# A change to a kernel

A Trainium2 kernel in raw Bass. Each change is traced through the code before it is run; then its result is given, and at the end why.

## The inputs

From the reference program:

~~~python
kernel_name = 'mk_gnn_ffn_d2_gnn_r16_cf9c41'
~~~

The reference program's inputs, by name, type and shape:

~~~text
x: float32 [625, 768]
src: int32 [10000]
dst: int32 [10000]
edge_type_34: int32 [10000]
L0_gnn_W1: float32 [768, 768]
L0_gnn_a_src1: float32 [8, 96]
L0_gnn_a_dst1: float32 [8, 96]
L0_gnn_b1: float32 [768]
L0_gnn_W2: float32 [768, 768]
L0_gnn_a_src2: float32 [1, 768]
L0_gnn_a_dst2: float32 [1, 768]
L0_gnn_b2: float32 [768]
L0_ffn_v_w: float32 [768]
L0_ffn_v_b: float32 []
L0_ffn_gate_w: float32 [768, 8]
L0_ffn_gate_b: float32 [8]
L0_ffn_w1: float32 [8, 768, 192]
L0_ffn_b1: float32 [8, 192]
L0_ffn_w2: float32 [8, 192, 768]
L0_ffn_b2: float32 [8, 768]
L0_ffn_out_w: float32 [2, 768]
L0_ffn_out_b: float32 [768]
L0_ffn_bk_scale: float32 [768]
L1_gnn_W_rel: float32 [34, 768, 768]
L1_gnn_W_root: float32 [768, 768]
L1_gnn_b_rgcn: float32 [768]
L1_gnn_W_gcn: float32 [768, 768]
L1_gnn_b_gcn: float32 [768]
L1_ffn_Wr: float32 [768, 8]
L1_ffn_w1: float32 [8, 768, 192]
L1_ffn_w3: float32 [8, 768, 192]
L1_ffn_w2: float32 [8, 192, 768]
L1_ffn_s1: float32 [768, 192]
L1_ffn_s3: float32 [768, 192]
L1_ffn_s2: float32 [192, 768]
~~~

## The kernel

This version passes the check below. Parts that the changes do not touch are left out, as marked.

~~~python
import concourse.bass as bass
from concourse import mybir
from contextlib import ExitStack, contextmanager
N, D = 625, 768
P = 125
T = N // P
K = D // 128
EDGES = 10000
EP = 125
ET = EDGES // EP
REL = 34
HEADS, HC = 8, D // 8
NE, F = 8, 192
# ... lines 14 to 16 left out
BC = 25
AHEAD = 8
RT = 2
MORE = -(-N // 128) - RT
# ... lines 21 to 27 stand in the diff
STAGES = [
    ("edges", [1, 1, 1, 1]), ("turn1", [2, 2, 1, 1]), ("mask", [2, 1, 1, 1]), ("ranks", [0, 1, 0, 0]),
    ("w1", [2, 1, 1, 1]), ("heads1", [HEADS] * 4),
# ... lines 31 to 41 stand in the diff
    _n = [a + b for a, b in zip(_n, _jobs)]
class Track:
    def __init__(self, eng, own):
        self.eng, self.own, self.n, self.extra = eng, own, 0, None
    def __call__(self, ins):
        ins.then_inc(self.own, 1)
        self.n += 1
        return ins
    def sync(self):
        self.eng.wait_ge(self.own, self.n if self.extra is None else self.n + self.extra)
    def do(self, ins):
        self(ins)
        self.sync()
    @contextmanager
    def turns(self, n, signals):
        start = self.n
        with self.eng.Fori(0, n) as i:
            self.extra = i * signals
            yield i
        assert self.n - start == signals, (self.n - start, signals)
        self.extra = None
        self.n = start + signals * n
def build(nc, x, src, dst, etype, w):
    f32, f32r, bf16 = mybir.dt.float32, mybir.dt.float32r, mybir.dt.bfloat16
    i32, u32, i16 = mybir.dt.int32, mybir.dt.uint32, mybir.dt.int16
    ALU, ACT, AX = mybir.AluOpType, mybir.ActivationFunctionType, mybir.AxisListType
    out = w["out"]
    z_dram = nc.dram_tensor("z_dram", [FIRST + MANY * 128, D], f32).ap()
    inv_dram = nc.dram_tensor("inv_dram", [REL * N, 1], f32).ap()
    zrow_dram = nc.dram_tensor("zrow_dram", [REL * N, 1], u32).ap()
    xn_dram = nc.dram_tensor("xn_dram", [N, D], f32).ap()
# ... lines 73 to 77 left out
    with ctx:
        def sb(name, shape, dt=f32, where=ctx):
            return where.enter_context(nc.sbuf_tensor(name, shape, dt))
        def sem(name):
            return ctx.enter_context(nc.semaphore(name))
        x_res = sb("x_res", [P, T, D])
        xn_all = sb("xn", [128, T, D])
# ... lines 85 to 100 left out
        dstf = sb("dstf", [EP, ET])
        zidx = sb("zidx", [EP, ET], u32)
# ... lines 103 to 110 stand in the diff
        node = sb("node", [128, RT])
        gate_sb = sb("gate_sb", [128, K, NE + 1])
# ... lines 113 to 116 left out
        PS = ctx.enter_context(nc.psum_tensor("PS", [128, 8 * BANK], f32))
        def slot(q):
            return PS[:, q * 2 * BANK:(q + 1) * 2 * BANK]
        full = [sem(f"slot{q}_full") for q in range(4)]
        free = [sem(f"slot{q}_free") for q in range(4)]
        act_step, dve_step, pool_step = sem("act_step"), sem("dve_step"), sem("pool_step")
# ... lines 123 to 143 left out
        split_hi, split_lo = sem("split_hi"), sem("split_lo")
        raw_loaded = [sem("raw_loaded0"), sem("raw_loaded1")]
        folded, fold_used, folds_begun = sem("folded"), sem("fold_used"), sem("folds_begun")
        pres_ready, pos_ready = sem("pres_ready"), sem("pos_ready")
        xn_stored, inlist_ready, rows_ready = sem("xn_stored"), sem("inlist_ready"), sem("rows_ready")
        x_gathered = [[sem(f"x_gathered{b}_{j}") for j in range(RT)] for b in range(2)]
# ... lines 150 to 159 stand in the diff
        h1_ready, xw_ready, xws_ready = sem("h1_ready"), sem("xw_ready"), sem("xws_ready")
        wa_ready, al_taken, weighted = sem("wa_ready"), sem("al_taken"), sem("weighted")
        earlier_ready = sem("earlier_ready")
        gathers_begun, maxima_begun = sem("gathers_begun"), sem("maxima_begun")
        out_stored = sem("out_stored")
        g = ExitStack()
        with g:
# ... lines 167 to 177 left out
            cidx = sb("cidx", [EP, 2, ET], u32, g)
            idxb = sb("idxb", [EP, 2, AHEAD], u32, g)
            evwb = sb("evwb", [EP, AHEAD], f32, g)
# ... lines 181 to 186 stand in the diff
            with ExitStack() as edges:
                tmp = [sb(f"tmp{b}", [128, D], f32, edges) for b in range(2)]
                iota34 = sb("iota34", [EP, REL], i16, edges)
                eint = sb("eint", [EP, 3, ET], i32, edges)
# ... lines 191 to 194 left out
                before = sb("before", [P, P], f32, edges)
            e1 = [sb(f"e1_{b}", [P, T, N], f32, g) for b in range(2)]
            e2 = [sb(f"e2_{b}", [P, T, N], f32, g) for b in range(2)]
# ... lines 198 to 230 left out
        with g:
            raw = sb("raw", [128, K, D], f32, g)
            whi = [sb(f"whi{b}", [128, K, D], f32r, g) for b in range(2)]
            wlo = [sb(f"wlo{b}", [128, K, D], f32r, g) for b in range(2)]
# ... lines 235 to 248 stand in the diff
            wgcn = sb("wgcn", [128, K, D], f32, g)
            rbrow = sb("rbrow", [1, D], f32, g)
            gbrow = sb("gbrow", [P, D], f32, g)
            hotf = [sb(f"hotf{b}", [EP, N], f32r, g) for b in range(2)]
            zg = [sb(f"zg{b}", [EP, D], f32, g) for b in range(4)]
            mhi = [sb(f"mhi{b}", [EP, D], f32r, g) for b in range(2)]
            mlo = [sb(f"mlo{b}", [EP, D], f32r, g) for b in range(2)]
            zib = [sb(f"zib{b}", [EP, 1], u32, g) for b in range(4)]
# ... lines 257 to 273 stand in the diff
        def _(sp):
            sp.dma_start(eint[:, 0, :], src.rearrange("(p j) -> p j", j=ET)).then_inc(ld_edges, 16)
# ... lines 276 to 290 left out
            sp.dma_start(inv_dram.rearrange("(t p r) o -> p t (r o)", p=P, r=REL), inv[:, :, :]).then_inc(inv_stored, 16)
            sp.dma_start(z_dram[FIRST:FIRST + FEW * 128, :], x[0:FEW * 128, :]).then_inc(z_begun, 16)
# ... lines 293 to 299 stand in the diff
                    sp.dma_start(z_dram[FIRST + n * 128:FIRST + n * 128 + rows, :], x[0:rows, :]).then_inc(z_begun, 16)
                sp.wait_ge(z_begun, 16 * -(-MANY // FEW))
                sp.sem_inc(z_filled, 1)
            with sp.Else():
# ... lines 304 to 323 left out
            wv = w["L1_gnn_W_rel"].rearrange("r (k p) n -> r p k n", p=128)
            KH = K // 2
            def load_raw(r, first):
                for half in range(2):
                    if not first:
                        sp.wait_ge(split_lo, r * 2 + half - 1)
                    sp.dma_start(raw[:, half * KH:(half + 1) * KH, :],
                                 wv[r, :, half * KH:(half + 1) * KH, :]).then_inc(raw_loaded[half], 16)
            load_raw(0, True)
            sp.wait_ge(xn_ready, 4 * T)
# ... lines 334 to 339 stand in the diff
            sp.dma_start(wgcn[:, :, :], w["L1_gnn_W_gcn"].rearrange("(k p) n -> p k n", p=128)).then_inc(ld_gcn, 16)
# ... lines 341 to 359 left out
        def _(pool):
# ... lines 361 to 389 left out
            with step.turns(ET // AHEAD, 3) as j:
                step.do(pool.tensor_copy(idxb[:, :, :], cidx[:, :, bass.ds(j * AHEAD, AHEAD)]))
                pool.sem_inc(gathers_begun, 1)
                for n in range(AHEAD):
                    pool.indirect_dma_start(evwb[:, n:n + 1], None, inv_dram,
                                            bass.IndirectOffsetOnAxis(ap=idxb[:, 0, n:n + 1], axis=0)).then_inc(evw_loaded, 16)
                    pool.indirect_dma_start(zidxb[:, n:n + 1], None, zrow_dram,
                                            bass.IndirectOffsetOnAxis(ap=idxb[:, 1, n:n + 1], axis=0)).then_inc(rows_loaded, 16)
                pool.wait_ge(evw_loaded, j * (16 * AHEAD) + 16 * AHEAD)
                step(pool.tensor_copy(evw[:, bass.ds(j * AHEAD, AHEAD)], evwb[:, :]))
                pool.wait_ge(rows_loaded, j * (16 * AHEAD) + 16 * AHEAD)
# ... lines 401 to 418 left out
            def gather_x(b, k):
                pool.wait_ge(rows_ready, 2 * k + b + 1)
                pool.sem_inc(gathers_begun, 1)
# ... lines 422 to 452 stand in the diff
                    for b in range(4):
                        pool.wait_ge(idx_used, j * 4 + b + 1)
# ... lines 455 to 461 stand in the diff
                gather_z(z_dram[0:FIRST + FEW * 128, :])
# ... lines 463 to 473 left out
        def _(act):
            step = Track(act, act_step)
            def evict(stage, q, k, dst_ap, src_ap, signal=None):
# ... lines 477 to 479 left out
                act.sem_inc(free[q], 1)
# ... lines 481 to 491 left out
            def product(stage, dst_of, signal):
                for t in range(T):
                    to = dst_of(t)
                    of = sides(t % 4)
# ... lines 496 to 520 left out
            def exps(b, h, k1, k2):
# ... lines 522 to 525 left out
                for t in range(T):
                    for q, to, bias in ((1, e1[b], hcol[b][:, t, 0:1]), (2, e2[b], rcol[b][:, t, 0:1])):
                        ins = act.activation(to[:, t, :].rearrange("p (t c) -> p t c", c=P), psT(q)[0:P, :, 0:P],
                                             ACT.Exp, bias=bias)
                        if t == T - 1:
                            step.do(ins)
                            act.sem_inc(free[q], 1)
# ... lines 533 to 559 left out
            act.sem_inc(free[1], 1)
            act.wait_ge(full[2], BEFORE["route1"][2] + 1)
            step.do(act.activation(b1T[:, :], slot(2)[:, 0:FK], ACT.Copy))
            act.sem_inc(free[2], 1)
            act.sem_inc(act_done, 1)
            def gelus(c, b, k):
                act.wait_ge(full[b], BEFORE["inner1"][b] + 1 + k)
                step.do(act.activation(hT[:, c, :], slot(b)[:, 0:N], ACT.Gelu_apprx_tanh, bias=b1T[:, c:c + 1]))
                act.sem_inc(free[b], 1)
# ... lines 569 to 572 left out
            turn("turn4")
# ... lines 574 to 620 stand in the diff
                        x_high(i + b, 1 - b, j)
# ... lines 622 to 633 stand in the diff
            for b in range(2):
# ... lines 635 to 641 stand in the diff
                step.extra = None
            assert step.n - start == A_STEPS, step.n - start
            step.n = start + A_STEPS * (REL // 2 - 2)
            for b in range(2):
                relation(REL // 2 - 1, b, b == 0, False)
# ... lines 647 to 652 stand in the diff
                act.wait_ge(hot_ready, i * 4 + z + 1)
                step.do(act.activation(mhi[b][:, :], zg[z][:, :], ACT.Copy, scale=gtmp[:, z:z + 1]))
# ... lines 655 to 663 left out
            for c in range(FK):
                act.wait_ge(full[0], BEFORE["inner2"][0] + 1 + c)
                step.do(act.activation(hT[:, c, :], slot(0)[:, 0:N], ACT.Silu))
                act.sem_inc(free[0], 1)
                act.sem_inc(act_done, 1)
            for c in range(2):
                act.wait_ge(full[0], BEFORE["shared"][0] + 1 + c)
                step.do(act.activation(hT[0:F // 2, FK + c, :], slot(0)[0:F // 2, 0:N], ACT.Silu))
                act.sem_inc(free[0], 1)
                act.sem_inc(act_done, 1)
        @block.vector
        def _(dve):
            step = Track(dve, dve_step)
            do = step.do
            def tt(o, a, b, op):
                return dve.tensor_tensor(o, a, b, op)
            def ts(o, a, s1, s2, op0, op1=None):
                return dve.tensor_scalar(o, a, s1, s2, op0) if op1 is None else dve.tensor_scalar(o, a, s1, s2, op0, op1)
            def free_slot(q):
                dve.sem_inc(free[q], 1)
# ... lines 684 to 705 left out
            def onehots(j, b, first):
# ... lines 707 to 710 left out
                dve.tensor_scalar(hot_dr[b][:, N:N + REL], iota34[:, :], ef[:, 2, bass.ds(j + b, 1)], None,
                                  ALU.is_equal).then_inc(onehots_ready, 1)
# ... lines 713 to 735 left out
            for t in range(T):
# ... lines 737 to 742 left out
                do(ts(negm[:, t, :].rearrange("p (t c) -> p t c", c=P), psT(t % 4)[0:P, :, 0:P], 0.0, t5[:, 6, t:t + 1],
                      ALU.is_equal, ALU.mult))
                free_slot(t % 4)
            dve.wait_ge(full[1], BEFORE["ranks"][1] + 1)
            do(dve.memset(pos[:, :, REL:REL + 1], 0.0))
# ... lines 748 to 770 stand in the diff
            do(tt(further[:, :, :], further[:, :, :], rel_row[:, 0, :].unsqueeze(1).broadcast_to([P, T, REL]), ALU.add))
            do(tt(further[:, :, :], further[:, :, :], pos[:, :, 0:REL], ALU.add))
            do(ts(zrow[:, :, :], further[:, :, :], 0.0, None, ALU.max))
# ... lines 774 to 843 left out
            def in_list(r, b):
# ... lines 845 to 848 left out
                dve.sem_inc(inlist_ready, 1)
            def rows(q, b):
                L = slot(q)[:, LIST:LIST + 2 * RT].rearrange("p (j c) -> p j c", c=2)
# ... lines 852 to 857 stand in the diff
            for b in range(2):
# ... lines 859 to 929 left out
            def spectral_steps():
# ... lines 931 to 985 left out
                for d in range(2):
                    X, Y = sol[:, d, 1:, :], sol[:, d, 0:BC, :]
# ... lines 988 to 1033 left out
            dve.sem_inc(layer_done, 1)
            norm(3, x_res)
# ... lines 1036 to 1074 stand in the diff
                if listed:
                    rows(0, b)
                if more:
                    free_slot(0)
                    w_low(i + b, 1 - b, 0, 1)
                if listed:
                    in_list(i * 2 + b + 3, 1 - b)
# ... lines 1082 to 1095 stand in the diff
                x_low(0, 0, j)
                free_slot(j)
            for b in range(2):
# ... lines 1099 to 1105 stand in the diff
                step.extra = None
            assert step.n - start == V_STEPS, step.n - start
# ... lines 1108 to 1113 stand in the diff
                if not first:
                    dve.wait_ge(msg_used, j + z - 1)
                step(dve.tensor_copy(gtmp[:, z:z + 1], evw[:, bass.ds(j + z, 1)]))
# ... lines 1117 to 1136 left out
            for q in range(4):
                dve.wait_ge(full[q], BEFORE["messages"][q] + 1)
# ... lines 1139 to 1211 left out
        def _(pe):
            def take(stage, q, k):
                n = k + BEFORE[stage][q]
                if not isinstance(n, int) or n > 0:
                    pe.wait_ge(free[q], n)
# ... lines 1217 to 1242 left out
            def turn(stage, source, ready):
                ready()
                for k in range(K):
# ... lines 1246 to 1248 left out
                    mm.then_inc(full[k % 4], 1)
            def product(stage, weights, turns_done, extra=None):
                pe.wait_ge(xT_ready, turns_done * K)
                for t in range(T):
# ... lines 1253 to 1262 left out
                    mm.then_inc(full[t % 4], 1)
            def spread(q, column):
# ... lines 1265 to 1267 left out
                mm.then_inc(full[q], 1)
            turn("turn1", xn, lambda: pe.wait_ge(xn_ready, T))
            pe.wait_ge(cnt_ready, 2)
            for i in range(T):
# ... lines 1272 to 1279 left out
                mm.then_inc(full[i % 4], 1)
# ... lines 1281 to 1289 left out
            mm.then_inc(full[1], 1)
# ... lines 1291 to 1302 left out
            def head_product(b, h):
# ... lines 1304 to 1309 left out
                mm.then_inc(full[3], 1)
# ... lines 1311 to 1321 left out
            def list_rows(q, hot, j0, n):
                for j in range(n):
                    for t in range(T):
                        mm = pe.matmul(slot(q)[:, LIST + 2 * j:LIST + 2 * j + 2], hot[:, t, (j0 + j) * 128:(j0 + j + 1) * 128],
                                       node_of[:, t, :], start=(t == 0), stop=(t == T - 1))
                return mm
            for b in range(2):
                pe.wait_ge(inlist_ready, b + 1)
                take("lists", b, 0)
                list_rows(b, inlist[b], 0, RT).then_inc(full[b], 1)
# ... lines 1332 to 1336 left out
            for i in range(T):
# ... lines 1338 to 1344 left out
                mm.then_inc(full[q], 1)
            turn("turn3", xn, lambda: pe.wait_ge(xn_ready, 3 * T))
            def logits(stage, weights, n, turns_done):
                pe.wait_ge(xT_ready, turns_done * K)
                take(stage, 0, 0)
                for t in range(T):
                    for k in range(K):
                        mm = pe.matmul(slot(0)[0:P, 16 * t:16 * t + n], xT[:, k, t * P:(t + 1) * P], weights[:, k, :],
                                       start=(k == 0), stop=(k == K - 1))
                mm.then_inc(full[0], 1)
# ... lines 1355 to 1358 left out
            for t in range(T):
                mm = pe.transpose(psT(1)[0:NE, t, 0:P], comb1[:, t, :], ident[0:P, 0:P])
            mm.then_inc(full[1], 1)
# ... lines 1362 to 1364 left out
            def inner(dst_ps, weights, c, rows=128):
                for k in range(K):
                    for o, n in ((0, BANK), (BANK, N - BANK)):
                        mm = pe.matmul(dst_ps[0:rows, o:o + n], weights[:, k, c * rows:(c + 1) * rows],
                                       xT[:, k, o:o + n], start=(k == 0), stop=(k == K - 1))
                return mm
            def weights_row(q, b, c):
                for t in range(T):
                    for o, p0, n in piece(0, t * P, P):
                        mm = pe.matmul(slot(q)[:, p0:p0 + n], combw[b][:, t, c * 128:(c + 1) * 128],
                                       ident[0:P, o:o + n], start=True, stop=True)
                mm.then_inc(full[q], 1)
# ... lines 1377 to 1388 left out
            def outer(stage, chunks, after):
                pe.wait_ge(ld_f2, 16 if stage == "outer1" else 48)
                for first, end in ((0, 4), (4, 5)):
                    for t in range(first, end):
                        take(stage, t % 4, t // 4)
                        for c, rows in chunks:
                            for s in range(2):
                                mm = pe.matmul(slot(t % 4)[0:P, s * BANK:s * BANK + HALF], hT[0:rows, c, t * P:(t + 1) * P],
                                               fw2[0:rows, c, s * HALF:(s + 1) * HALF], start=(c == 0),
                                               stop=(after is None and c == chunks[-1][0]))
                        if after is None:
                            mm.then_inc(full[t % 4], 1)
# ... lines 1401 to 1403 left out
            def spectral(t):
# ... lines 1405 to 1407 left out
                for s in range(2):
                    o = slot(t % 4)[0:P, s * BANK:s * BANK + HALF]
                    pe.matmul(o, combT[:, t * P:(t + 1) * P], b2r[:, s * HALF:(s + 1) * HALF], start=False, stop=False)
                    mm = pe.matmul(o, feats[:, t * P:(t + 1) * P], specw[:, s * HALF:(s + 1) * HALF],
                                   start=False, stop=True)
                mm.then_inc(full[t % 4], 1)
            pe.wait_ge(act_done, 1)
# ... lines 1415 to 1483 stand in the diff
                for part in (mhi[b], mlo[b]):
                    for i in range(T):
                        for o, c, m in piece(0, i * D, D):
                            mm = pe.matmul(PS[0:P, c:c + m], hotf[b][:, i * P:(i + 1) * P], part[:, o:o + m],
                                           start=start and part is mhi[b] and c % BANK == 0, stop=False, skip_group_check=True)
                mm.then_inc(msg_used, 1)
# ... lines 1490 to 1497 left out
            for i in range(T):
                for o, c, m in piece(0, i * D, D):
# ... lines 1500 to 1502 left out
                    mm = pe.matmul(PS[0:P, c:c + m], ones[0:1, 0:P], rbrow[:, o:o + m],
                                   start=False, stop=True, skip_group_check=True)
            mm.then_inc(full[0], 1)
            pe.wait_ge(full[0], BEFORE["messages"][0] + 1)
# ... lines 1507 to 1512 left out
            for i in range(T):
                take("gcn", i % 4, i // 4)
                for t in range(T):
                    for s in range(2):
                        mm = pe.matmul(slot(i % 4)[0:P, s * BANK:s * BANK + HALF], cnt[:, t, i * P:(i + 1) * P],
                                       xws[:, t, s * HALF:(s + 1) * HALF], start=(t == 0), stop=(t == T - 1))
                mm.then_inc(full[i % 4], 1)
# ... lines 1520 to 1597 left out
~~~

## The check

Each version is built for the chip and then run in the instruction-level simulator with its race detector on. The run must end, and the outputs must be finite and agree with the reference within bounds. A version can fail by a data race, a semaphore race, a deadlock, NaN or inf, wrong values, a read of memory that it has not written, or a refusal by the build. The simulator fills memory that was never written with NaN and refuses most reads of bytes that still belong to an earlier tile.

## Change 1, to the kernel above

~~~diff
--- before.py
+++ after.py
@@ -21,7 +21,7 @@
 LIST = 1000
 FIRST = REL * RT * 128
 FEW = 4
-MANY = -(-EDGES * MORE // ((RT + 1) * 128 + 1))
+MANY = -(-EDGES * MORE // ((RT + MORE - 1) * 128 + 1))
 HALF = D // 2
 BANK = 512
 EPS = 1e-5
@@ -31,11 +31,13 @@
     ("turn2", [2, 2, 1, 1]), ("lists", [1, 1, 0, 0]), ("w2", [2, 1, 1, 1]), ("heads2", [3, 1, 1, 3]),
     ("turn3", [2, 2, 1, 1]), ("route1", [1, 1, 1, 0]), ("inner1", [6, 6, 6, 6]),
     ("outer1", [2, 1, 1, 1]),
-    ("turn4", [2, 2, 1, 1]), ("relations", [REL + 2 * MORE * REL, REL, REL + MORE * REL, REL]),
+    ("turn4", [2, 2, 1, 1]), ("relations", [REL] * 4),
     ("messages", [1, 1, 1, 1]), ("turn5", [2, 2, 1, 1]), ("wgcn", [2, 1, 1, 1]), ("gcn", [2, 1, 1, 1]),
     ("turn6", [2, 2, 1, 1]), ("route2", [1, 0, 0, 0]),
     ("inner2", [12, 12, 12, 8]), ("shared", [2, 2, 0, 0]), ("outer2", [2, 1, 1, 1]),
 ]
+def at(i, b, per, more=0):
+    return i * (2 * per) + (b * per + more)
 BEFORE, _n = {}, [0, 0, 0, 0]
 for _name, _jobs in STAGES:
     BEFORE[_name] = list(_n)
@@ -103,8 +105,8 @@
         iota16 = sb("iota16", [P, T * 128], i16)
         pos = sb("pos", [P, T, REL + 1])
         poscol = sb("poscol", [P, T])
-        rel_n = sb("rel_n", [1, REL], i32)
-        ran_before = sb("ran_before", [1, REL + 1], i32)
+        more_n = sb("more_n", [1, 1], i32)
+        more_at = sb("more_at", [1, 2, MANY], i32)
         node_of = sb("node_of", [P, T, 2], bf16)
         inlist = [sb(f"inlist{b}", [P, T, RT * 128], bf16) for b in range(2)]
         xrow = sb("xrow", [128, 2, RT], u32)
@@ -150,10 +152,12 @@
         z_stored = [[sem(f"z_stored{b}_{j}") for j in range(RT)] for b in range(2)]
         xhi_ready, xlo_ready = sem("xhi_ready"), sem("xlo_ready")
         zrow_ready, zrow_stored, z_begun, z_filled = sem("zrow_ready"), sem("zrow_stored"), sem("z_begun"), sem("z_filled")
-        inlist_m_ready, rows_m_ready, x_m_gathered = sem("inlist_m_ready"), sem("rows_m_ready"), sem("x_m_gathered")
-        xhi_m_ready, xlo_m_ready = sem("xhi_m_ready"), sem("xlo_m_ready")
-        x_m_ready, z_m_stored, stores_begun = sem("x_m_ready"), sem("z_m_stored"), sem("stores_begun")
-        rows_loaded = sem("rows_loaded")
+        m_inlist, m_listed, m_rows, m_gathered = sem("m_inlist"), sem("m_listed"), sem("m_rows"), sem("m_gathered")
+        m_loaded = [sem("m_loaded0"), sem("m_loaded1")]
+        m_split_hi, m_split_lo, m_turned, m_xhi, m_xlo = sem("m_split_hi"), sem("m_split_lo"), sem("m_turned"), sem("m_xhi"), sem("m_xlo")
+        m_product, m_taken, m_stored, act_more, dve_more = sem("m_product"), sem("m_taken"), sem("m_stored"), sem("act_more"), sem("dve_more")
+        tiles_begun = sem("tiles_begun")
+        more_ready, stores_begun, rows_loaded = sem("more_ready"), sem("stores_begun"), sem("rows_loaded")
         gathered = [sem(f"gathered{b}") for b in range(4)]
         msg_hi, msg_ready, msg_used, hot_ready = sem("msg_hi"), sem("msg_ready"), sem("msg_used"), sem("hot_ready")
         ld_root, ld_gcn = sem("ld_root"), sem("ld_gcn")
@@ -181,6 +185,7 @@
             zidxb = sb("zidxb", [EP, AHEAD], u32, g)
             zrow = sb("zrow", [P, T, REL], u32, g)
             further = sb("further", [P, T, REL], f32, g)
+            smore = sb("smore", [1, 2, MANY], f32, g)
             ran = sb("ran", [P, 3, REL], f32, g)
             rel_row = sb("rel_row", [P, 3, REL], f32, g)
             inv = sb("inv", [P, T, REL], f32, g)
@@ -235,14 +240,7 @@
             xg = [[sb(f"xg{b}_{j}", [128, D], f32, g) for j in range(RT)] for b in range(2)]
             xhi = [[sb(f"xhi{b}_{j}", [128, K, 128], f32r, g) for j in range(RT)] for b in range(2)]
             xlo = [[sb(f"xlo{b}_{j}", [128, K, 128], f32r, g) for j in range(RT)] for b in range(2)]
-            xg_m = sb("xg_m", [128, D], f32, g)
-            xhi_m = sb("xhi_m", [128, K, 128], f32r, g)
-            xlo_m = sb("xlo_m", [128, K, 128], f32r, g)
-            inlist_m = sb("inlist_m", [P, T, 128], bf16, g)
-            row_m = sb("row_m", [128, 2], f32, g)
-            xrow_m = sb("xrow_m", [128, 1], u32, g)
         zb = [[xn_all[:, 2 * b + j, :] for j in range(RT)] for b in range(2)]
-        zb_m = xn_all[:, 4, :]
         g = ExitStack()
         with g:
             wroot = sb("wroot", [128, K, D], f32, g)
@@ -257,17 +255,11 @@
             h1 = sb("h1", [P, T, D], f32, g)
             xws = sb("xws", [P, T, D], f32, g)
             gtmp = sb("gtmp", [P, D], f32, g)
-        def beyond(eng, r, tile, skip):
-            n = eng.value_load(rel_n[0:1, bass.ds(r, 1)], min_val=0, max_val=N)
-            with eng.If(n > RT * 128):
-                tile(RT)
-                with eng.If(n > (RT + 1) * 128):
-                    for j in range(RT + 1, RT + MORE):
-                        tile(j)
-                with eng.Else():
-                    skip(MORE - 1)
-            with eng.Else():
-                skip(MORE)
+        def further_tiles(eng, tile):
+            total = eng.value_load(more_n[0:1, 0:1], min_val=0, max_val=MANY)
+            with eng.If(total > 0):
+                with eng.Fori(0, total) as m:
+                    tile(m)
         psT = lambda q: slot(q)[:, 0:T * 128].rearrange("p (t c) -> p t c", c=128)
         block = ctx.enter_context(nc.Block())
         @block.sync
@@ -293,7 +285,8 @@
             sp.wait_ge(z_begun, 16)
             sp.wait_ge(zrow_ready, 1)
             sp.dma_start(zrow_dram.rearrange("(t p r) o -> p t (r o)", p=P, r=REL), zrow[:, :, :]).then_inc(zrow_stored, 16)
-            total = sp.value_load(ran_before[0:1, REL:REL + 1], min_val=0, max_val=REL * MORE)
+            sp.wait_ge(more_ready, 1)
+            total = sp.value_load(more_n[0:1, 0:1], min_val=0, max_val=MANY)
             with sp.If(total > FEW):
                 for n in range(FEW, MANY, FEW):
                     rows = min(FEW, MANY - n) * 128
@@ -334,6 +327,16 @@
             sp.dma_start(xn_dram.rearrange("(t p) d -> p t d", p=P), xn).then_inc(xn_stored, 16)
             with sp.Fori(1, REL) as r:
                 load_raw(r, False)
+            sp.wait_ge(split_lo, 2 * REL)
+            sp.wait_ge(more_ready, 1)
+            sp.sem_inc(m_split_lo, 2)
+            def further_weights(m):
+                rel = sp.value_load(more_at[0:1, 0, bass.ds(m, 1)], min_val=0, max_val=REL - 1)
+                for half in range(2):
+                    sp.wait_ge(m_split_lo, m * 2 + half + 1)
+                    sp.dma_start(raw[:, half * KH:(half + 1) * KH, :],
+                                 wv[bass.ds(rel, 1), :, half * KH:(half + 1) * KH, :].rearrange("r p k n -> p (r k) n")).then_inc(m_loaded[half], 16)
+            further_tiles(sp, further_weights)
             sp.wait_ge(layer_done, 3)
             sp.dma_start(wroot[:, :, :], w["L1_gnn_W_root"].rearrange("(k p) n -> p k n", p=128)).then_inc(ld_root, 16)
             sp.dma_start(rbrow[:, :], w["L1_gnn_b_rgcn"].rearrange("(a d) -> a d", a=1)).then_inc(ld_root, 16)
@@ -422,31 +425,20 @@
                 for j in range(RT):
                     pool.indirect_dma_start(xg[b][j][:, :], None, xn_dram,
                                             bass.IndirectOffsetOnAxis(ap=xrow[:, b, j:j + 1], axis=0)).then_inc(x_gathered[b][j], 16)
-            def tile_m(r, j):
-                n = r * MORE + (j - RT) + 1
-                pool.wait_ge(rows_m_ready, n)
-                pool.sem_inc(gathers_begun, 1)
-                pool.indirect_dma_start(xg_m[:, :], None, xn_dram,
-                                        bass.IndirectOffsetOnAxis(ap=xrow_m[:, :], axis=0)).then_inc(x_m_gathered, 16)
-                ran = pool.value_load(ran_before[0:1, bass.ds(r, 1)], min_val=0, max_val=REL * MORE)
-                pool.wait_ge(x_m_gathered, ran * 16 + 16 * (j - RT + 1))
-                pool.sem_inc(x_m_ready, 1)
-            def skip_m(n):
-                pool.sem_inc(x_m_ready, n)
             pool.wait_ge(layer_done, 2)
             pool.wait_ge(xn_stored, 16)
-            pool.wait_ge(pos_ready, 1)
             gather_x(0, 0)
             gather_x(1, 0)
-            def relation(i, b, more):
-                if more:
-                    gather_x(b, i + 1)
-                beyond(pool, i * 2 + b, lambda j: tile_m(i * 2 + b, j), skip_m)
-            with pool.Fori(0, REL // 2 - 1) as i:
+            with pool.Fori(1, REL // 2) as i:
                 for b in range(2):
-                    relation(i, b, True)
-            for b in range(2):
-                relation(REL // 2 - 1, b, False)
+                    gather_x(b, i)
+            def further_gather(m):
+                pool.wait_ge(m_rows, m + 1)
+                pool.sem_inc(gathers_begun, 1)
+                pool.indirect_dma_start(xg[0][0][:, :], None, xn_dram,
+                                        bass.IndirectOffsetOnAxis(ap=xrow[:, 0, 0:1], axis=0)).then_inc(m_gathered, 16)
+            pool.wait_ge(more_ready, 1)
+            further_tiles(pool, further_gather)
             pool.wait_ge(layer_done, 3)
             def gather_z(z_rows):
                 with pool.Fori(0, ET // 4) as j:
@@ -455,7 +447,7 @@
                         pool.sem_inc(gathers_begun, 1)
                         pool.indirect_dma_start(zg[b][:, :], None, z_rows,
                                                 bass.IndirectOffsetOnAxis(ap=zib[b][:, :], axis=0)).then_inc(gathered[b], 16)
-            total = pool.value_load(ran_before[0:1, REL:REL + 1], min_val=0, max_val=REL * MORE)
+            total = pool.value_load(more_n[0:1, 0:1], min_val=0, max_val=MANY)
             with pool.If(total > FEW):
                 gather_z(z_dram)
             with pool.Else():
@@ -574,47 +566,25 @@
             KH = K // 2
             def w_high(i, b, *halves):
                 for half in halves:
-                    act.wait_ge(raw_loaded[half], (i * 2 + b) * 16 + 16)
+                    act.wait_ge(raw_loaded[half], at(i, b, 16, 16))
                     step.do(act.activation(whi[b][:, half * KH:(half + 1) * KH, :],
                                            raw[:, half * KH:(half + 1) * KH, :], ACT.Copy))
                     act.sem_inc(split_hi, 1)
             def columns_of(q):
                 return slot(q)[:, 0:K * 128].rearrange("p (k c) -> p k c", k=K)
             def x_high(i, b, j):
-                r = i * 2 + b
-                if j == 1 or isinstance(r, int) and r == 0:
-                    act.wait_ge(full[j], BEFORE["relations"][j] + 1 + r)
-                else:
-                    act.wait_ge(full[0], BEFORE["relations"][0] + 1 - 2 * MORE + r * (1 + 2 * MORE))
+                act.wait_ge(full[j], at(i, b, 1, BEFORE["relations"][j] + 1))
                 step.do(act.activation(xhi[b][j][:, :, :], columns_of(j), ACT.Copy))
                 act.sem_inc(xhi_ready, 1)
             def z_out(i, b, j, first):
-                r = i * 2 + b
-                act.wait_ge(full[2 + j], BEFORE["relations"][2 + j] + 1 + (r * (1 + MORE) if j == 0 else r))
+                act.wait_ge(full[2 + j], at(i, b, 1, BEFORE["relations"][2 + j] + 1))
                 if not first:
                     act.wait_ge(z_stored[b][j], i * 16)
                 step.do(act.activation(zb[b][j].rearrange("p (b c) -> p b c", b=2),
                                        slot(2 + j).rearrange("p (b c) -> p b c", c=BANK)[:, :, 0:HALF], ACT.Copy))
                 act.sem_inc(free[2 + j], 1)
                 act.sem_inc(stores_begun, 1)
-                act.dma_start(z_dram[bass.ds(r * (RT * 128) + j * 128, 128), :], zb[b][j]).then_inc(z_stored[b][j], 16)
-            def tile_m(r, j, turned):
-                n = r * MORE + (j - RT)
-                act.wait_ge(full[0], BEFORE["relations"][0] + 1 + turned + r * (1 + 2 * MORE) + 2 * (j - RT) + 2)
-                step.do(act.activation(xhi_m[:, :, :], columns_of(0), ACT.Copy))
-                act.sem_inc(xhi_m_ready, 1)
-                act.wait_ge(full[2], BEFORE["relations"][2] + r * (1 + MORE) + 1 + (j - RT) + 1)
-                step.do(act.activation(zb_m.rearrange("p (b c) -> p b c", b=2),
-                                       slot(2).rearrange("p (b c) -> p b c", c=BANK)[:, :, 0:HALF], ACT.Copy))
-                act.sem_inc(free[2], 1)
-                ran = act.value_load(ran_before[0:1, bass.ds(r, 1)], min_val=0, max_val=MANY - (j - RT + 1))
-                act.dma_start(z_dram[bass.ds(ran * 128 + (FIRST + (j - RT) * 128), 128), :], zb_m).then_inc(z_m_stored, 16)
-                act.wait_ge(z_m_stored, ran * 16 + 16 * (j - RT + 1))
-                act.sem_inc(stores_begun, 1)
-            def skip_m(n):
-                act.sem_inc(act_step, 2 * n)
-                act.sem_inc(xhi_m_ready, n)
-                act.sem_inc(free[2], n)
+                act.dma_start(z_dram[bass.ds(at(i, b, RT * 128, j * 128), 128), :], zb[b][j]).then_inc(z_stored[b][j], 16)
             def relation(i, b, more, first):
                 for j in range(RT):
                     if more:
@@ -622,12 +592,8 @@
                         if j == 0:
                             w_high(i + b, 1 - b, 0, 1)
                     z_out(i, b, j, first)
-                n = step.n
-                beyond(act, i * 2 + b, lambda j: tile_m(i * 2 + b, j, int(more)), skip_m)
-                assert step.n - n == 2 * MORE
             act.wait_ge(z_filled, 1)
             act.wait_ge(xn_stored, 16)
-            act.wait_ge(pos_ready, 1)
             w_high(0, 0, 0, 1)
             for j in range(RT):
                 x_high(0, 0, j)
@@ -635,7 +601,7 @@
                 relation(0, b, True, True)
             with act.Fori(1, REL // 2 - 1) as i:
                 start = step.n
-                A_STEPS = 2 * (2 + 2 * RT + 2 * MORE)
+                A_STEPS = 2 * (2 + 2 * RT)
                 step.extra = (i - 1) * A_STEPS
                 for b in range(2):
                     relation(i, b, True, False)
@@ -647,6 +613,27 @@
             for b in range(2):
                 for j in range(RT):
                     act.wait_ge(z_stored[b][j], REL // 2 * 16)
+            def further_tile(m):
+                mine = Track(act, act_more)
+                mine.extra = m * 4
+                for half in range(2):
+                    act.wait_ge(m_loaded[half], m * 16 + 16)
+                    mine.do(act.activation(whi[0][:, half * KH:(half + 1) * KH, :],
+                                           raw[:, half * KH:(half + 1) * KH, :], ACT.Copy))
+                    act.sem_inc(m_split_hi, 1)
+                act.wait_ge(m_turned, m + 1)
+                mine.do(act.activation(xhi[0][0][:, :, :], columns_of(0), ACT.Copy))
+                act.sem_inc(m_xhi, 1)
+                act.wait_ge(m_product, m + 1)
+                mine.do(act.activation(zb[0][0].rearrange("p (b c) -> p b c", b=2),
+                                       slot(2).rearrange("p (b c) -> p b c", c=BANK)[:, :, 0:HALF], ACT.Copy))
+                act.sem_inc(m_taken, 1)
+                assert mine.n == 4
+                act.dma_start(z_dram[bass.ds(m * 128 + FIRST, 128), :], zb[0][0]).then_inc(m_stored, 16)
+                act.wait_ge(m_stored, m * 16 + 16)
+                act.sem_inc(stores_begun, 1)
+            act.wait_ge(more_ready, 1)
+            further_tiles(act, further_tile)
             act.sem_inc(layer_done, 1)
             def high(i, b, z):
                 act.wait_ge(gathered[z], i * 16 + 16)
@@ -748,23 +735,21 @@
             do(dve.scalar_tensor_tensor(pos[:, :, 0:REL], slot(1)[0:P, 0:T * REL].rearrange("p (t r) -> p t r", t=T), 1.0,
                                         pres[:, :, :], ALU.add, ALU.mult))
             step(ts(pos[:, :, :], pos[:, :, :], -1.0, None, ALU.add))
-            do(dve.tensor_copy(rel_n[:, :], slot(1)[0:1, BANK:BANK + REL]))
             do(dve.tensor_copy(ran[:, 0, :], slot(1)[0:P, BANK:BANK + REL]))
             free_slot(1)
-            do(ts(ran[:, 1, :], ran[:, 0, :], float((RT + 1) * 128), float(MORE - 1), ALU.is_gt, ALU.mult))
-            do(dve.scalar_tensor_tensor(ran[:, 2, :], ran[:, 0, :], float(RT * 128), ran[:, 1, :], ALU.is_gt, ALU.add))
+            do(ts(ran[:, 2, :], ran[:, 0, :], float(RT * 128), None, ALU.is_gt))
+            for j in range(RT + 1, RT + MORE):
+                do(dve.scalar_tensor_tensor(ran[:, 2, :], ran[:, 0, :], float(j * 128), ran[:, 2, :], ALU.is_gt, ALU.add))
             do(dve.tensor_copy(ran[:, 0, :], ran[:, 2, :]))
             n, a, b = 1, 0, 1
             while n < REL:
                 step(dve.tensor_copy(ran[:, b, 0:n], ran[:, a, 0:n]))
                 do(tt(ran[:, b, n:REL], ran[:, a, n:REL], ran[:, a, 0:REL - n], ALU.add))
                 n, a, b = 2 * n, b, a
-            do(dve.tensor_copy(ran_before[:, REL:REL + 1], ran[0:1, a, REL - 1:REL]))
-            do(tt(ran[:, a, :], ran[:, a, :], ran[:, 2, :], ALU.subtract))
-            do(dve.tensor_copy(ran_before[:, 0:REL], ran[0:1, a, :]))
-            dve.sem_inc(pos_ready, 1)
+            upto = a
+            do(tt(rel_row[:, 2, :], ran[:, upto, :], ran[:, 2, :], ALU.subtract))
             dve.wait_ge(consts_ready, 2)
-            do(dve.scalar_tensor_tensor(rel_row[:, 1, :], ran[:, a, :], 128.0, rel_row[:, 0, :], ALU.mult, ALU.subtract))
+            do(dve.scalar_tensor_tensor(rel_row[:, 1, :], rel_row[:, 2, :], 128.0, rel_row[:, 0, :], ALU.mult, ALU.subtract))
             do(ts(rel_row[:, 1, :], rel_row[:, 1, :], float(FIRST - RT * 128), None, ALU.add))
             do(ts(further[:, :, :], pos[:, :, 0:REL], float(RT * 128), None, ALU.is_ge))
             do(tt(further[:, :, :], further[:, :, :], rel_row[:, 1, :].unsqueeze(1).broadcast_to([P, T, REL]), ALU.mult))
@@ -852,6 +837,19 @@
                 do(dve.tensor_copy(node[:, :], L[:, :, 0]))
                 do(dve.scalar_tensor_tensor(xrow[:, b, :], L[:, :, 1], float(P), node[:, :], ALU.mult, ALU.add))
                 dve.sem_inc(rows_ready, 1)
+            over = e2[1][0:1, :, :].rearrange("p t n -> p (t n)")[:, 0:MANY * REL].rearrange("p (m r) -> p m r", r=REL)
+            of = smore[:, :, :]
+            by_tile = lambda a: a.unsqueeze(1).broadcast_to([1, MANY, REL])
+            do(tt(over, by_tile(ran[0:1, upto, :]), iota16[0:1, 0:MANY].unsqueeze(2).broadcast_to([1, MANY, REL]), ALU.is_le))
+            do(dve.tensor_reduce(of[:, 0, :], over, AX.X, ALU.add))
+            do(tt(over, over, by_tile(ran[0:1, 2, :]), ALU.mult))
+            do(dve.tensor_reduce(of[:, 1, :], over, AX.X, ALU.add))
+            step(ts(more_at[:, 0, :], of[:, 0, :], float(REL - 1), None, ALU.min))
+            do(tt(of[:, 1, :], iota16[0:1, 0:MANY], of[:, 1, :], ALU.subtract))
+            do(ts(of[:, 1, :], of[:, 1, :], float(RT), float(RT + MORE - 1), ALU.add, ALU.min))
+            step(dve.tensor_copy(more_at[:, 1, :], of[:, 1, :]))
+            do(dve.tensor_copy(more_n[:, :], ran[0:1, upto, REL - 1:REL]))
+            dve.sem_inc(more_ready, 1)
             dve.wait_ge(consts_ready, 2)
             for b in range(2):
                 in_list(b, b)
@@ -1036,39 +1034,16 @@
             KH = K // 2
             def w_low(i, b, *halves):
                 for half in halves:
-                    dve.wait_ge(split_hi, (i * 2 + b) * 2 + half + 1)
+                    dve.wait_ge(split_hi, at(i, b, 2, half + 1))
                     s = slice(half * KH, (half + 1) * KH)
                     do(tt(wlo[b][:, s, :], raw[:, s, :], whi[b][:, s, :].bitcast(f32), ALU.subtract))
                     dve.sem_inc(split_lo, 1)
             def columns_of(q):
                 return slot(q)[:, 0:K * 128].rearrange("p (k c) -> p k c", k=K)
             def x_low(i, b, j):
-                dve.wait_ge(xhi_ready, (i * 2 + b) * RT + j + 1)
+                dve.wait_ge(xhi_ready, at(i, b, RT, j + 1))
                 do(tt(xlo[b][j][:, :, :], columns_of(j), xhi[b][j][:, :, :].bitcast(f32), ALU.subtract))
                 dve.sem_inc(xlo_ready, 1)
-            def tile_m(r, j, turned):
-                n = r * MORE + (j - RT)
-                for t in range(T):
-                    step(dve.tensor_scalar(inlist_m[:, t, :], iota16[:, j * 128:(j + 1) * 128], poscol[:, t:t + 1], None, ALU.is_equal))
-                step.sync()
-                dve.sem_inc(inlist_m_ready, 1)
-                job = BEFORE["relations"][0] + 1 + turned + r * (1 + 2 * MORE) + 2 * (j - RT)
-                dve.wait_ge(full[0], job + 1)
-                do(dve.tensor_copy(row_m[:, :], slot(0)[:, LIST:LIST + 2]))
-                do(dve.scalar_tensor_tensor(xrow_m[:, :], row_m[:, 1:2], float(P), row_m[:, 0:1], ALU.mult, ALU.add))
-                free_slot(0)
-                dve.sem_inc(rows_m_ready, 1)
-                dve.wait_ge(xhi_m_ready, n + 1)
-                do(tt(xlo_m[:, :, :], columns_of(0), xhi_m[:, :, :].bitcast(f32), ALU.subtract))
-                free_slot(0)
-                dve.sem_inc(xlo_m_ready, 1)
-            M_STEPS = T + 3
-            def skip_m(n):
-                dve.sem_inc(dve_step, M_STEPS * n)
-                dve.sem_inc(inlist_m_ready, n)
-                dve.sem_inc(rows_m_ready, n)
-                dve.sem_inc(xlo_m_ready, n)
-                dve.sem_inc(free[0], 2 * n)
             def relation(i, b, listed, more):
                 if more:
                     x_low(i + b, 1 - b, 0)
@@ -1082,14 +1057,6 @@
                 if more:
                     x_low(i + b, 1 - b, 1)
                     free_slot(1)
-                def tile_first(j):
-                    if j == RT:
-                        step(dve.tensor_copy(poscol[:, :], pos[:, :, bass.ds(i * 2 + b, 1)].rearrange("p t o -> p (t o)")))
-                        step.sync()
-                    tile_m(i * 2 + b, j, int(more))
-                n = step.n
-                beyond(dve, i * 2 + b, tile_first, lambda n: (skip_m(n), dve.sem_inc(dve_step, 1) if n == MORE else None))
-                assert step.n - n == M_STEPS * MORE + 1, step.n - n
             in_list(2, 0)
             w_low(0, 0, 0, 1)
             for j in range(RT):
@@ -1099,7 +1066,7 @@
                 relation(0, b, True, True)
             with dve.Fori(1, REL // 2 - 1) as i:
                 start = step.n
-                V_STEPS = 2 * (6 + 2 + 2 + 2 + M_STEPS * MORE + 1)
+                V_STEPS = 2 * (6 + 2 + 2 + 2)
                 step.extra = (i - 1) * V_STEPS
                 for b in range(2):
                     relation(i, b, True, True)
@@ -1108,6 +1075,33 @@
             step.n = start + V_STEPS * (REL // 2 - 2)
             for b in range(2):
                 relation(REL // 2 - 1, b, False, b == 0)
+            def further_tile(m):
+                mine = Track(dve, dve_more)
+                mine.extra = m * F_STEPS
+                rel = dve.value_load(more_at[0:1, 0, bass.ds(m, 1)], min_val=0, max_val=REL - 1)
+                tile = dve.value_load(more_at[0:1, 1, bass.ds(m, 1)], min_val=RT, max_val=RT + MORE - 1)
+                mine.do(dve.tensor_copy(poscol[:, :], pos[:, :, bass.ds(rel, 1)].rearrange("p t o -> p (t o)")))
+                for t in range(T):
+                    mine(dve.tensor_scalar(inlist[0][:, t, 0:128], iota16[:, bass.ds(tile * 128, 128)], poscol[:, t:t + 1], None,
+                                           ALU.is_equal))
+                mine.sync()
+                dve.sem_inc(m_inlist, 1)
+                dve.wait_ge(m_listed, m + 1)
+                mine.do(dve.tensor_copy(node[:, 0:1], slot(0)[:, LIST:LIST + 1]))
+                mine.do(dve.scalar_tensor_tensor(xrow[:, 0, 0:1], slot(0)[:, LIST + 1:LIST + 2], float(P), node[:, 0:1],
+                                                 ALU.mult, ALU.add))
+                dve.sem_inc(m_rows, 1)
+                for half in range(2):
+                    dve.wait_ge(m_split_hi, m * 2 + half + 1)
+                    s = slice(half * KH, (half + 1) * KH)
+                    mine.do(tt(wlo[0][:, s, :], raw[:, s, :], whi[0][:, s, :].bitcast(f32), ALU.subtract))
+                    dve.sem_inc(m_split_lo, 1)
+                dve.wait_ge(m_xhi, m + 1)
+                mine.do(tt(xlo[0][0][:, :, :], columns_of(0), xhi[0][0][:, :, :].bitcast(f32), ALU.subtract))
+                dve.sem_inc(m_xlo, 1)
+                assert mine.n == F_STEPS
+            F_STEPS = 1 + T + 2 + 2 + 1
+            further_tiles(dve, further_tile)
             dve.wait_ge(layer_done, 3)
             def message(j, z, first, more=True):
                 b = z % 2
@@ -1415,69 +1409,62 @@
             pe.wait_ge(inner_done, FK)
             outer("outer1", [(c, 128) for c in range(FK)], spectral)
             turn("turn4", xn, lambda: pe.wait_ge(xn_ready, 4 * T))
-            def turn_rows(q, rows_of):
+            def turn_rows(q, rows_of, done):
                 for k in range(K):
                     mm = pe.transpose(slot(q)[:, k * 128:(k + 1) * 128], rows_of[:, k * 128:(k + 1) * 128], ident[:, :])
-                mm.then_inc(full[q], 1)
-            def take_r(q, n):
-                pe.wait_ge(free[q], BEFORE["relations"][q] + n)
-            def relation_product(q, hi, lo, b):
+                mm.then_inc(done, 1)
+            def take_r(q, i, b):
+                pe.wait_ge(free[q], at(i, b, 1, BEFORE["relations"][q]))
+            def relation_product(q, hi, lo, b, done):
                 for k in range(K):
                     for part, (a, wt) in enumerate(((hi, whi[b]), (hi, wlo[b]), (lo, whi[b]))):
                         for s in range(2):
                             mm = pe.matmul(slot(q)[:, s * BANK:s * BANK + HALF], a[:, k, :],
                                            wt[:, k, s * HALF:(s + 1) * HALF],
                                            start=(k == 0 and part == 0), stop=(k == K - 1 and part == 2))
-                mm.then_inc(full[q], 1)
-            def tile_m(r, b, j, turned):
-                n = r * MORE + (j - RT) + 1
-                job = 1 + turned + r * (1 + 2 * MORE) + 2 * (j - RT)
-                pe.wait_ge(inlist_m_ready, n)
-                take_r(0, job)
-                list_rows(0, inlist_m, 0, 1).then_inc(full[0], 1)
-                pe.wait_ge(x_m_ready, n)
-                take_r(0, job + 1)
-                turn_rows(0, xg_m)
-                pe.wait_ge(xlo_m_ready, n)
-                take_r(2, r * (1 + MORE) + 1 + (j - RT))
-                relation_product(2, xhi_m, xlo_m, b)
+                mm.then_inc(done, 1)
             def relation(i, b, listed, more):
-                r = i * 2 + b
                 if more:
                     if listed:
-                        pe.wait_ge(inlist_ready, r + 3)
-                    take_r(0, 1 + r * (1 + 2 * MORE))
+                        pe.wait_ge(inlist_ready, at(i, b, 1, 3))
+                    take_r(0, i, b + 1)
                     if listed:
                         list_rows(0, inlist[b], 0, RT)
-                    pe.wait_ge(x_gathered[1 - b][0], (i + b) * 16 + 16)
-                    turn_rows(0, xg[1 - b][0])
-                pe.wait_ge(split_lo, r * 2 + 2)
-                pe.wait_ge(xlo_ready, r * RT + 1)
-                take_r(2, r * (1 + MORE))
-                relation_product(2, xhi[b][0], xlo[b][0], b)
+                    pe.wait_ge(x_gathered[1 - b][0], at(i, b, 8, 16) if b == 0 else at(i, b, 8, 24))
+                    turn_rows(0, xg[1 - b][0], full[0])
+                pe.wait_ge(split_lo, at(i, b, 2, 2))
+                pe.wait_ge(xlo_ready, at(i, b, RT, 1))
+                take_r(2, i, b)
+                relation_product(2, xhi[b][0], xlo[b][0], b, full[2])
                 if more:
-                    take_r(1, 1 + r)
-                    pe.wait_ge(x_gathered[1 - b][1], (i + b) * 16 + 16)
-                    turn_rows(1, xg[1 - b][1])
-                pe.wait_ge(xlo_ready, r * RT + 2)
-                take_r(3, r)
-                relation_product(3, xhi[b][1], xlo[b][1], b)
-                def skip_m(n):
-                    tiles = MORE - n
-                    pe.wait_ge(full[0], BEFORE["relations"][0] + 1 + int(more) + r * (1 + 2 * MORE) + 2 * tiles)
-                    pe.sem_inc(full[0], 2 * n)
-                    pe.wait_ge(full[2], BEFORE["relations"][2] + r * (1 + MORE) + 1 + tiles)
-                    pe.sem_inc(full[2], n)
-                beyond(pe, r, lambda j: tile_m(r, b, j, int(more)), skip_m)
+                    take_r(1, i, b + 1)
+                    pe.wait_ge(x_gathered[1 - b][1], at(i, b, 8, 16) if b == 0 else at(i, b, 8, 24))
+                    turn_rows(1, xg[1 - b][1], full[1])
+                pe.wait_ge(xlo_ready, at(i, b, RT, 2))
+                take_r(3, i, b)
+                relation_product(3, xhi[b][1], xlo[b][1], b, full[3])
             for j in range(RT):
-                take_r(j, 0)
+                take_r(j, 0, 0)
                 pe.wait_ge(x_gathered[0][j], 16)
-                turn_rows(j, xg[0][j])
+                turn_rows(j, xg[0][j], full[j])
             with pe.Fori(0, REL // 2 - 1) as i:
                 for b in range(2):
                     relation(i, b, True, True)
             for b in range(2):
                 relation(REL // 2 - 1, b, False, b == 0)
+            def further_tile(m):
+                pe.wait_ge(m_inlist, m + 1)
+                list_rows(0, inlist[0], 0, 1).then_inc(m_listed, 1)
+                pe.wait_ge(m_gathered, m * 16 + 16)
+                turn_rows(0, xg[0][0], m_turned)
+                pe.wait_ge(m_split_lo, m * 2 + 4)
+                pe.wait_ge(m_xlo, m + 1)
+                relation_product(2, xhi[0][0], xlo[0][0], 0, m_product)
+                pe.wait_ge(m_taken, m + 1)
+                pe.sem_inc(tiles_begun, 1)
+            for q in range(4):
+                take("messages", q, 0)
+            further_tiles(pe, further_tile)
             for q in range(4):
                 take("messages", q, 0)
             def scatter(b, start):
~~~

### Trace

1. Hunks in order.
 - `MANY` gets divisor `(RT + MORE - 1) * 128 + 1`. The "relations" stage becomes `[REL] * 4`, and `at` is added.
 - `rel_n` and `ran_before` become `more_n` and `more_at`. The `_m` semaphores become an `m_*` family. `smore` is added and the `_m` tiles are removed.
 - `beyond` becomes `further_tiles`, a loop over all further tiles after the relations.
 - SP waits `more_ready` before the z fill and reloads weights per tile.
 - Pool, ACT, DVE and PE each lose `tile_m`/`skip_m` and gain one loop body on the b=0 buffers, slots 0 and 2.
 - DVE's prefix sum keeps `upto`, and a table is built in `e2[1]`.

2. Sizes. N=625 gives 5 blocks, so MORE=3 and MANY=ceil(30000/513)=59. A relation needs at least 257, 385 or 513 nodes for 1, 2 or 3 further tiles; the cheapest is 171 per tile, so 10000 edges give at most 58. The fill runs n=4..56, 14 DMAs plus the first, and the wait is 16*ceil(59/4)=240=15*16. The last store ends at FIRST+59*128, the size of `z_dram`. SBUF gains about 1 KiB and loses several KiB of `_m` tiles.

3. Is the tile table right? `ran[:, 2]` is (n>256)+(n>384)+(n>512). Doubling runs n=1,2,4,8,16,32, six swaps, so `upto`=0 and row 2 is intact. For counts 0,1,2, `upto` is 0,1,3. At m=0, `is_le` holds for r=0, so rel=1, before=0, tile=2. At m=1 rel=2, before=1, tile=2; at m=2 tile=3. That agrees with `zrow`, whose base is FIRST + 128*exclusive + pos-256. Entries past the total are clipped to 33 and 4, inside the value_load bounds. `iota16` is 640 wide and tile 4 ends at 640.

4. Are table operands legal and ordered? `over` takes 59*34=2006 of 3125 floats on one partition of `e2[1]`. Its tensor operands are all SBUF. Each dependent step is `do`; the two bare `step`s are covered by the sync of the `more_n` copy, after which `more_ready` rises. Whether ACT may still touch `e2[1]` there lies in left-out lines. `lists` follows `heads1` in slot order, but the exact DVE position is not printed. `rel_row[:, 2, :]` is a plane already allocated.

5. Who orders the `more_n` reads? SP, Pool and ACT wait `more_ready`. PE does not. PE passes `pe.wait_ge(inlist_ready, b + 1)`, raised by DVE after the table in program order and after its sync, so PE's read is ordered. DVE reads its own synced result. No reader of `pos_ready` needs more: it guarded only `rel_n`/`ran_before`.

6. Could SP's earlier `more_ready` wait deadlock? It stands before the loads in lines 304-323, while DVE now raises it later than the old `zrow_ready`. If DVE needed one of those loads first, there would be a cycle. Those lines are left out; nothing printed shows such a need.

7. Relation counts. Slot 0 has one job per relation: list plus transpose share it. DVE frees it once initially and 33 times in `relation`: 34. `take_r(0, i, b + 1)` is BEFORE+r+1. `x_gathered` for b=0 is 16i+16; for b=1, 16i+8+24=16(i+1)+16, as before. `z_out` offset is r*256+128j. ACT steps per relation are 2+2+2=6, so 12 per trip equals A_STEPS; DVE 6+2+2+2=12, times 2 equals V_STEPS. In the last pair only b=0 turns another relation.

8. Pool's new loop waits `rows_ready` 2i+b+1 for i=1..16, ending at 34. Overwriting `xg[b]` is safe: `rows(0, b)` follows full[0] of a PE job issued after the transposes of `xg[b]`, and the Trainium skill's TensorE page states that matmuls start and complete in program order.

9. Tile m=0, raw and weights. SP waits `split_lo` 68, adds 2 to `m_split_lo`, and passes waits 1 and 2. SP's own 2 meets both waits, so they do not rest on DVE's increments. At m=1 the waits are 3 and 4, DVE's halves of m=0. PE waits m*2+4: 2 from SP plus 2 from DVE at m=0. A middle m=10 gives 24=2+22. Each half has its own DMA semaphore, and the next load follows consumption of the last.

10. Is the weight DMA accepted? `wv[bass.ds(rel, 1), ...].rearrange("r p k n -> p (r k) n")` merges a size-1 dim with k=3. The r stride is not 3 times the k stride, but with count 1 the merge has a meaning. Whether the builder takes it is not printed. Shape [128,3,768] equals the raw half.

11. Trip order on slot 0. PE passes `take("messages", q, 0)` for all four slots. The list goes to columns 1000-1001, bank 1 of the slot; DVE reads them, then `m_rows`, the gather and `m_gathered` precede the transposes over columns 0-767. ACT reads, then `m_xhi`, then DVE reads, then `m_xlo`, then PE's product on slot 2. No two engines meet in a bank. Only one DVE PSUM input appears in the `xrow` instruction.

12. Reuse at m+1. `whi[0]` and `xhi[0][0]` are written by ACT after `m_product` of m; `wlo[0]` after `m_split_hi` of m+1, which is later. `inlist[0]` and `xrow` are written after `m_listed` and after PE saw `m_gathered`. `zb[0][0]` is protected by `act.wait_ge(m_stored, m * 16 + 16)`. Slot 2 is rewritten only after `m_taken`. At m=0 the last users of `whi[0]`, `wlo[0]` and `xhi[0][0]` are relation 32; ACT's final `z_out` on relation 33's full[3] follows them.

13. Is there a cycle in a trip? DVE list, PE list, DVE rows, Pool gather, PE turn, ACT xhi, DVE xlo, PE product, ACT store: DVE's intermediate `m_split_hi` wait needs only SP and ACT, which need nothing from PE of this trip. Counts: F_STEPS=1+5+2+2+1=11; ACT's 4 match the assert. `extra` scales with m.

14. In the loop ACT waits each store, and after the loop it raises `layer_done`; SP, Pool and DVE wait for 3. PE's messages start after `m_taken` and `m_xlo`, so the slots are free. With total 0 all loops skip alike.

15. No fault follows from the printed lines. The riskiest accesses are the size-1 rearrange with a runtime relation and the scratch in `e2[1]`, whose ordering is partly unprinted; in the tile loop the riskiest is reuse of slot 0, closed by `pe.wait_ge(m_xlo, m + 1)` and `pe.wait_ge(m_taken, m + 1)`. The forecast is that the version passes.

Verdict before the run: it passes the check (chance of passing: 77 in 100).

### Result

The version passed the check.

## Why change 1 passed

A near version read memory that it had not written, or went out of bounds:

~~~text
RuntimeError: Attempt to read data for sbuf tensor more_n (id: 27) accessed memory that's uninitialized
~~~

From that version to this one:

~~~diff
--- before.py
+++ after.py
@@ -286,4 +286,5 @@
             sp.wait_ge(zrow_ready, 1)
             sp.dma_start(zrow_dram.rearrange("(t p r) o -> p t (r o)", p=P, r=REL), zrow[:, :, :]).then_inc(zrow_stored, 16)
+            sp.wait_ge(more_ready, 1)
             total = sp.value_load(more_n[0:1, 0:1], min_val=0, max_val=MANY)
             with sp.If(total > FEW):
~~~

It could most easily have broken at SP's first `total = sp.value_load(more_n[0:1, 0:1], ...)`, the one deciding `sp.If(total > FEW)`. What keeps it right is the `sp.wait_ge(more_ready, 1)` in front of it.

The near version differs by that line alone. Its run stopped on a read of `more_n` as uninitialized. The message names the tensor, not the reader; the reader is likely this SP load.

`sp.wait_ge(zrow_ready, 1)` cannot stand in for the wait. In the kernel before, `ran_before` was written ahead of the `do(ts(zrow...))`, so by DVE's program order `zrow_ready` covered it. The change removes those copies and writes `more_n` later, at the end of the table code, by `do(dve.tensor_copy(more_n...))`. `dve.sem_inc(more_ready, 1)` follows that synced copy, so a wait on it covers the write. SP's second `more_ready` wait, before `further_weights`, comes too late for the first read.

The rule comes from the Trainium skill's architecture page: engines run in parallel and synchronize only through semaphores. The message confirms what follows when the wait is absent. Both results are simulator runs; neither version was run on a chip.

The trace in hindsight. Step 5 decided it by asking who orders the `more_n` reads and naming SP's wait. It did not say that `zrow_ready` comes too early to replace it, and step 6 weighed the same wait only as a possible cycle. The pass settles, for the simulator, the doubts of steps 4, 6 and 10: the `e2[1]` scratch, the earlier wait and the size-1 rearrange. Steps 4 and 6 rested partly on left-out lines, and step 10 on unprinted builder behaviour. Recounted: 59*34=2006 of 3125 floats.

To carry over. When a change moves the write of a value that other engines load later than the semaphore that used to cover it, check for each engine that its first load waits on a semaphore raised after the new write.
